# A change to a kernel

A Trainium2 kernel in raw Bass. Each change is traced through the code before it is run; then its result is given, and at the end why.

## The inputs

The reference program's inputs, by name, type and shape:

~~~text
L0_attn_x: float32 [16, 512, 256]
L0_attn_Wq: float32 [256, 256]
L0_attn_bq: float32 [256]
L0_attn_Wk: float32 [256, 256]
L0_attn_bk: float32 [256]
L0_attn_Wv: float32 [256, 256]
L0_attn_bv: float32 [256]
L0_attn_Wo: float32 [256, 256]
L0_ffn_router_w: float32 [8, 256]
L0_ffn_router_b: float32 [8]
L0_ffn_temperature: float32 [1]
L0_ffn_wg: float32 [8, 256, 512]
L0_ffn_wp: float32 [8, 256, 512]
L0_ffn_wo: float32 [8, 512, 256]
~~~

## The kernel

This version passes the check below. Parts that the changes do not touch are left out, as marked.

~~~python
from contextlib import ExitStack
import concourse.bass as bass
from concourse import mybir
ALU = mybir.AluOpType
ACT = mybir.ActivationFunctionType
AX_X = mybir.AxisListType.X
F32 = mybir.dt.float32
U32 = mybir.dt.uint32
BF16 = mybir.dt.bfloat16
P = 128
NEG = -1.0e9
LN_EPS = 1e-5
Q_PART = (0, 0, 1, 0, 2, 1)
# ... lines 14 to 65 stand in the diff
        return sum(jobs_in(i, bank) for i in range(b)) + jobs_before(b, name, arg) + 1
    ahead = jobs_in(0, bank) + jobs_in(1, bank) - 2 * jobs_in(2, bank)
    return b * jobs_in(2, bank) + (ahead + jobs_before(2, name, arg) + 1)
def build(nc, x, Wq, bq, Wk, bk, Wv, bv, Wo, router_w, router_b, temperature, wg, wp, wo, out, dbg=None):
    B, N, E = x.shape
    H, D = 16, E // 16
    NE, _, FF = wg.shape
    KT = E // P
    TT = N // P
    GROUPS, GH = 4, 4
    STEP = GH * TT
    UNITS = GROUPS * STEP
# ... lines 78 to 82 left out
    BATCH_TILES = B * TT
    SCALE = float(D) ** -0.5
    J = BATCH_TILES
    TOP = 2
    REGION = B * N + P
    MIN_TILES = TOP * B * N // P
    NT = (TOP * B * N + NE * (P - 1)) // P
# ... lines 90 to 95 stand in the diff
    with ExitStack() as ctx:
        def sb(name, shape, dt):
# ... lines 98 to 100 left out
        def sem(name):
            return ctx.enter_context(nc.semaphore(name))
# ... lines 103 to 106 left out
        stacks = sb("stacks", [P, 2, H, N], BF16)
# ... lines 108 to 112 left out
        xc = sb("xc", [P, KT, N], F32)
# ... lines 114 to 118 left out
        attc = sb("attc", [P, KT, N], F32)
        xres = sb("xres", [P, TT, E], F32)
        srow = sb("srow", [P, TOP, TT, ROW], F32)
        xn = srow[:, 0, :, 0:E]
# ... lines 123 to 137 left out
        wvT = sb("wvT", [P, KT, E], F32)
        woT = sb("woT", [P, KT, E], F32)
# ... lines 140 to 190 left out
        slots_d = nc.dram_tensor("slots_scratch", (NE * REGION + (NT - MIN_TILES + 1) * P, ROW), F32, kind="Internal").ap()
# ... lines 192 to 207 left out
        ln_done = [sem("ln1_done"), sem("ln2_done")]
# ... lines 209 to 213 left out
        job_full = [sem("job_full0"), sem("job_full1")]
        job_read = [sem("job_read0"), sem("job_read1")]
# ... lines 216 to 222 left out
        base_set = sem("base_set")
        base_stored = sem("base_stored")
# ... lines 225 to 227 left out
        part_max_set, col_max_set = sem("part_max_set"), sem("col_max_set")
# ... lines 229 to 236 left out
        table_set = sem("table_set")
        pads_set = sem("pads_set")
# ... lines 239 to 245 stand in the diff
        tinT_full, tinT_read = sem("tinT_full"), sem("tinT_read")
        g_full, g_read = sem("g_full"), sem("g_read")
# ... lines 248 to 255 left out
        def is_reg(v):
            return not isinstance(v, int)
        def wait(eng, s, v):
            if is_reg(v) or v > 0:
                eng.wait_ge(s, v)
        def wait_apart(eng, s, v):
            wait(eng, s, v)
            if is_reg(v):
                eng.sem_inc(passed, 1)
        def here(b, who):
            return True if is_reg(b) else present(b, who)
        def over_batches(eng, body):
            for b in range(3):
                body(b)
            with eng.Fori(3, B - 1) as b:
# ... lines 271 to 280 stand in the diff
        def _(pe):
            def mm(o, l, r, start=True, stop=True):
                return nc.tensor.matmul(o, l, r, start=start, stop=stop)
            pe.wait_ge(ident_set, 3)
            pe.wait_ge(w_loaded, 16 * 4)
            for m in range(4):
                for e in range(KT):
# ... lines 288 to 295 left out
            pe.wait_ge(w_copied, 7)
            for e in range(KT):
# ... lines 298 to 307 stand in the diff
                    rows16 = o[0:3 * GH, :].bitcast(BF16)
                    for t in range(TT):
                        last = nc.tensor.transpose(rows16[:, t * P:(t + 1) * P],
                                                   mxparts[:, arg % 2, t, :, :].rearrange("p i h -> p (i h)"), identb[:, :])
                elif name in ("q_proj", "k_proj"):
# ... lines 313 to 328 stand in the diff
                        last = nc.tensor.transpose(o[:, t * P:(t + 1) * P], xin[:, t, arg * P:(arg + 1) * P], ident[:, :])
                elif name == "out_rows":
                    bb = b if arg == 0 else b - 1
                    pe.wait_ge(o_read, bb * GROUPS + arg + 1)
# ... lines 333 to 361 stand in the diff
                        last = mm(o[:, 0:NE], ones[:, :], ex[:, t, :], t == 0, t == TT - 1)
                elif name == "ranks":
                    pe.wait_ge(sel_set, b - 1)
# ... lines 365 to 371 stand in the diff
                if s == 0:
                    pe.wait_ge(stack_placed[g], (b + 1) * 16 * 2 * PAIRS)
                    if not is_reg(b) and b == 0:
                        pe.wait_ge(edges_placed, 16 * 7)
                wait(pe, s1_read, n - 1)
                mm(s1[:, s % 2, :], qst[0:MAX_ROW, h, t * P:(t + 1) * P], kst[0:MAX_ROW, h, :]).then_inc(s1_full, 1)
            def score_keys(b, g, u):
                n = b * UNITS + g * STEP + u
# ... lines 380 to 382 left out
                wait(pe, exp_done, n - {0: 1, 1: 4, 2: 4}.get(u, 3) + 1)
                mm(s2[:, u % 3, :], kst[0:SROWS, h, t * P:(t + 1) * P], qst[0:SROWS, h, :]).then_inc(s2_full, 1)
            def weigh_values(b, g, t):
                pe.wait_ge(exp_done, b * UNITS + g * STEP + GH * (t + 1))
                if t == 0:
                    wait(pe, o_read, b * GROUPS + g)
                    name = ("v_proj", g // 2)
                    vb = b
                    wait(pe, job_read[bank_of(*name)], filled(vb, *name))
# ... lines 392 to 395 left out
            def body(b):
                for step in range(GROUPS):
                    g2 = (step + 2) % GROUPS
                    b2 = b if step >= 2 else b - 1
                    g3 = (step + 1) % GROUPS
                    b3 = b if step >= 3 else b - 1
                    do2 = here(b, "cur" if step >= 2 else "prev")
                    do3 = here(b, "cur" if step >= 3 else "prev")
                    for s in range(STEP):
                        if here(b, "cur"):
                            score_max(b, step, s)
                        if do2:
                            score_keys(b2, g2, s)
                        if s == 2 and do3:
# ... lines 410 to 417 stand in the diff
                for t in range(TT):
                    last = nc.tensor.transpose(s1[:, e, t * P:(t + 1) * P], xin[:, t, e * P:(e + 1) * P], ident[:, :])
                last.then_inc(w_turned, 1)
            for qk in range(2):
                w = (wqT, wkT)[qk]
                pe.wait_ge(w_copied, 11)
                for e in range(KT):
                    last = mm(misc[:, qk, :], w[:, e, 0:P], xc[:, e, :], e == 0, e == KT - 1)
# ... lines 426 to 429 left out
            def turn_in(i):
                pe.wait_ge(tin_loaded, 16 * (i + 1))
                wait(pe, tinT_read, i)
# ... lines 433 to 435 left out
            def up(i, w, o, expert, full, read):
                pe.wait_ge(tinT_read, i + 1)
                wait(pe, read, i)
# ... lines 439 to 442 left out
            def turn_hidden(i):
                pe.wait_ge(h_set, i + 1)
                wait(pe, hT_read, i)
# ... lines 446 to 448 left out
            def down(i, expert):
                pe.wait_ge(hT_read, i + 1)
                wait(pe, y_read, i)
# ... lines 452 to 481 left out
        def _(act):
# ... lines 483 to 499 left out
            copy(rwT[:, :, :], s1[:, 0, 0:KT * NE].rearrange("p (k n) -> p k n", k=KT)).then_inc(w_copied, 1)
# ... lines 501 to 503 left out
            for e in range(KT):
                act.wait_ge(w_turned, 10 + e)
                copy(xc[:, e, :], s1[:, e, :]).then_inc(w_copied, 1)
# ... lines 507 to 509 left out
            for qk in range(2):
                act.wait_ge(w_turned, 12 + qk)
                project_out(qk, 0, misc[:, qk, :], qk32[:, qk, 0, :])
                project_out(qk, 0, misc[:, qk, :], parts[:, 0, qk, 0, :]).then_inc(w_copied, 1)
            def job(b, name, arg):
                bank = bank_of(name, arg)
                src = misc[:, bank, :]
                wait_job(act, b, name, arg)
                if name == "max_rows":
                    bb = b if same_batch(arg) else b - 1
                    pg, pb = (arg - 1) % GROUPS, (bb if arg else bb - 1)
                    wait(act, max_placed[pg], (pb + 1) * 16 * 3)
                    last = copy(mrows[:, :], src[0:3 * GH, :].bitcast(BF16)[:, 0:N])
                elif name in ("q_proj", "k_proj"):
                    qk = 0 if name == "q_proj" else 1
                    n = b if arg else b + 1
                    wait(act, parts_set[arg], 2 * n)
                    project_out(qk, arg, src, qk32[:, qk, arg, :])
                    for g in (2 * arg, 2 * arg + 1):
                        wait(act, stack_placed[g], n * 16 * 2 * PAIRS)
# ... lines 530 to 546 stand in the diff
                last.then_inc(job_read[bank], 1)
            def exps(b, g, u):
                n = b * UNITS + g * STEP + u
                t = u // GH
                act.wait_ge(s2_full, n + 1)
                if u % GH == 0:
                    wait(act, pv_part, (b * GROUPS + g) * TT + t - 1)
                nc.scalar.activation(prob[:, t % 2, u % GH, :], s2[:, u % 3, :], ACT.Exp).then_inc(exp_done, 1)
            def outputs(b, g):
# ... lines 556 to 559 left out
                it = pb + 1 if pg else pb
                if is_reg(n) or n > 0:
# ... lines 562 to 579 stand in the diff
                for step in range(GROUPS):
                    g2 = (step + 2) % GROUPS
                    b2 = b if step >= 2 else b - 1
                    g3 = (step + 1) % GROUPS
                    b3 = b if step >= 3 else b - 1
                    for s in range(STEP):
                        if here(b, "cur" if step >= 2 else "prev"):
                            exps(b2, g2, s)
                        if s == 3 and here(b, "cur" if step >= 3 else "prev"):
# ... lines 589 to 595 stand in the diff
                if not last:
                    act.wait_ge(g_full, i + 1)
                    wait(act, h_set, i)
                    nc.scalar.activation(gsb[:, :], s1[:, 0, :], ACT.Relu).then_inc(g_read, 1)
                if not first:
                    act.wait_ge(hT_full, i)
                    wait(act, y_full, i - 1)
# ... lines 603 to 609 left out
        def _(dve):
# ... lines 611 to 617 left out
            def ln_statistics(which, src, b, tiles):
                if 0 in tiles:
                    wait(dve, ln_done[which], b * TT)
                for t in tiles:
                    nc.vector.bn_stats(stats[:, which, t, :], src[:, t, :]).then_inc(ln_stats[which], 1)
            def ln_means(which, b):
                for t in range(TT):
                    wait_apart(dve, ln_stats[which], b * TT + t + 1)
                    nc.vector.bn_aggr(mv[:, which, t, :], stats[:, which, t, :]).then_inc(ln_mean[which], 1)
            def ln_apply(which, dst, src, b, tiles):
                dve.wait_ge(ln_rstd[which], b + 1)
                for t in tiles:
                    nc.vector.tensor_scalar(dst[:, t, :], src[:, t, :], mv[:, which, t, 0:1], rstd[:, which, t:t + 1],
                                            ALU.subtract, ALU.mult).then_inc(ln_done[which], 1)
            def job(b, name, arg):
                bank = bank_of(name, arg)
                src = misc[:, bank, :]
                wait_job(dve, b, name, arg)
                if name == "v_proj":
                    wait(dve, pv_part, ((b - 1) * GROUPS + 2 * arg + 2) * TT)
                    last = nc.vector.tensor_tensor(
# ... lines 639 to 641 left out
                        .broadcast_to([P, TT, 8, D]), ALU.add)
                elif name == "out_rows":
                    bb = b if arg == 0 else b - 1
                    rows = src.rearrange("p (t h d) -> p t h d", t=TT, h=GH)
                    pa, it = (arg - 1) % GROUPS, (b - 1 if arg == 1 else b)
                    if is_reg(b) or b > 1 or (arg, b) not in ((0, 0),):
                        wait(dve, job_read[bank_of("out_rows", pa)], filled(it, "out_rows", pa))
# ... lines 649 to 657 stand in the diff
                        rden[:, :, :].unsqueeze(3).broadcast_to([P, TT, GH, D]), ALU.mult)
                elif name == "att_out":
                    if arg == 0:
                        dve.wait_ge(xres_loaded, 16 * b)
                    last = nc.vector.tensor_tensor(xres[:, 2 * arg:2 * arg + 2, :],
                                                   src.rearrange("p (t e) -> p t e", t=2),
                                                   xres[:, 2 * arg:2 * arg + 2, :], ALU.add)
                elif name == "router":
                    last = tt(sc[:, :, :], src[:, 0:TT * NE].rearrange("p (t n) -> p t n", t=TT), per_expert(rbb[:, :]),
                              ALU.add)
                elif name == "ranks":
                    tt(slotf[:, :, :], src[:, 0:TT * NE].rearrange("p (t n) -> p t n", t=TT),
                       per_expert(next_slot[:, :]), ALU.add).then_inc(slotf_set, 1)
                    dve.wait_ge(slotf_set, b - 1)
                    last = tt(next_slot[:, :], next_slot[:, :], src[:, TT * NE:(TT + 1) * NE], ALU.add)
                last.then_inc(job_read[bank], 1)
            routed = [0]
            ROUTE_LINKS = 29
            def route(n, at):
                def link(ins):
# ... lines 678 to 741 stand in the diff
                    link(red(posf[:, :, :], sel[:, :, :, :], AX_X, ALU.add))
                    nc.vector.tensor_copy(sidx[:, :, :], posf[:, :, :]).then_inc(srow_set, 1)
                    assert routed[0] == ROUTE_LINKS
            def maxima(b, g, s):
                n = b * UNITS + g * STEP + s
                if s == 0:
                    wait(dve, mparts_set, b * GROUPS + g - 1)
# ... lines 749 to 751 left out
            def body(b):
                for step in range(GROUPS):
                    for s in range(STEP):
                        if here(b, "cur"):
                            maxima(b, step, s)
                        at = (step, s)
                        if here(b, "next"):
# ... lines 759 to 762 left out
                            if at == (0, 9):
                                ln_means(0, b + 1)
# ... lines 765 to 785 stand in the diff
            ln_statistics(0, xin, 0, range(TT))
            ln_means(0, 0)
            ln_apply(0, xin, xin, 0, range(TT))
# ... lines 789 to 799 left out
            wait(dve, job_read[bank_of("ranks", 0)], filled(B + 1, "ranks", 0))
# ... lines 801 to 821 left out
            def turn_out(i):
                dve.wait_ge(tinT_full, i + 1)
                nc.vector.tensor_copy(meta[:, 0, :], tin[:, E:E + 2]).then_inc(meta_taken, 1)
                nc.vector.tensor_copy(tinT[:, :, :], s2[:, 2, 0:KT * P].rearrange("p (k n) -> p k n", k=KT))\
                    .then_inc(tinT_read, 1)
            def tile(i, first=False, last=False):
                if not last:
                    dve.wait_ge(p_full, i + 1)
                    dve.wait_ge(g_read, i + 1)
                    wait(dve, hT_full, i)
# ... lines 832 to 834 left out
                if not first:
                    dve.wait_ge(y_full, i)
                    wait(dve, y_added, 16 * (i - 1))
                    nc.vector.tensor_copy(yidx[:, :], meta[:, 2, 0:1]).then_inc(y_read_meta, 1)
                    ts(ysb[:, :], s2[:, 1, 0:E], meta[:, 2, 1:2], None, ALU.mult).then_inc(y_read, 1)
# ... lines 840 to 858 left out
        def _(pool):
# ... lines 860 to 867 left out
            nc.gpsimd.memset(edge[:, K_LAST, N - 1:N], 1.0).then_inc(edge_set, 1)
# ... lines 869 to 871 left out
            nc.gpsimd.memset(edge[:, Q_LAST, N - 1:N], NEG).then_inc(edge_set, 1)
            def rsqrt(which, b):
                wait_apart(pool, ln_mean[which], TT * (b + 1))
                nc.gpsimd.tensor_scalar(varp[:, which, :], mv[:, which, :, 1], LN_EPS, None, ALU.add)\
                    .then_inc(ln_varp[which], 1)
                wait_apart(pool, ln_varp[which], b + 1)
                nc.gpsimd.tensor_tensor(rstd[:, which, :], varp[:, which, :], nhalf[:, :], ALU.pow)\
                    .then_inc(ln_rstd[which], 1)
# ... lines 880 to 885 left out
            def split_qk(b, m, qk):
                n = 4 * b + 2 * m + qk
                if is_reg(n) or n > 0:
                    if qk == 1:
                        wait_apart(pool, parts_set[m], 2 * b + 1)
                    elif m == 1:
                        wait_apart(pool, parts_set[0], 2 * b + 2)
                    else:
                        wait_apart(pool, parts_set[1], 2 * b)
                hi, mid, lo = (parts[:, m, qk, i, :] for i in range(3))
                split_rest(qk32[:, qk, m, :], hi, mid, lo, rest[:, :], split_step, parts_set[m], n)
            def split_max(b, g):
                n = GROUPS * b + g
                value = mx[:, g % 2, :, :]
                hi, mid, lo = (mxparts[:, g % 2, :, i, :] for i in range(3))
                if is_reg(n) or n > 1:
                    pg, it = {0: (2, b - 1), 1: (3, b), 2: (0, b), 3: (1, b)}[g]
                    wait_apart(pool, job_full[bank_of("max_rows", pg)], filled(it, "max_rows", pg))
                wait_apart(pool, mparts_set, n)
                wait_apart(pool, s1_read, b * UNITS + STEP * (g + 1))
                nc.gpsimd.tensor_copy(hi, value).then_inc(mhigh_set, 1)
                wait_apart(pool, mhigh_set, n + 1)
                split_rest(value, hi, mid, lo, mxleft[:, :, :], msplit_step, mparts_set, n)
            pool.wait_ge(const_set, 2)
            rsqrt(0, 0)
            for qk in range(2):
                pool.wait_ge(w_copied, 12 + qk)
                split_qk(0, 0, qk)
            def scatter(n, c):
                if c == 0:
# ... lines 916 to 950 stand in the diff
            nc.gpsimd.affine_select(out=lower[:, :], in_=ones[:, :], compare_op=ALU.is_gt, fill=0.0, base=0,
                                    pattern=[[1, P]], channel_multiplier=-1).then_inc(route_const, 1)
            nc.gpsimd.memset(chosen[:, :, :], 0.0).then_inc(route_const, 1)
            for o, pattern, base, mult in (
                    (srow[:, 0, :, E], [[P, TT]], -N, 1), (srow[:, 1, :, E], [[P, TT]], -N, 1),
# ... lines 956 to 958 left out
                    (padrow[:, E:E + 1], [[1, 1]], B * N, 1)):
# ... lines 960 to 967 left out
            def add(i):
# ... lines 969 to 971 left out
                nc.gpsimd.indirect_dma_start(out, bass.IndirectOffsetOnAxis(ap=yidx[:, :], axis=0), ysb[:, :], None,
                                             compute_op=ALU.add).then_inc(y_added, 16)
            pool.wait_ge(base_stored, 16 * (B + 1))
# ... lines 975 to 979 left out
        def _(sp):
            def rows(t, b):
                return t[bass.ds(b * N, N), :].rearrange("(t p) e -> p t e", p=P)
# ... lines 983 to 985 left out
            sp.dma_start(xin[:, :, :], rows(x_flat, 0)).then_inc(x_loaded, 16)
# ... lines 987 to 993 left out
            with nc.allow_non_contiguous_dma("rows for all partitions"):
                sp.dma_start(bvb[:, :], bv.unsqueeze(0).broadcast_to([P, E])).then_inc(small_loaded, 16)
# ... lines 996 to 1003 left out
            def place_stack(b, g):
                m, half = g // 2, g % 2
                wait_apart(sp, parts_set[m], 2 * (b + 1))
                wait_apart(sp, s2_full, (b - 1) * UNITS + (g + 1) * STEP)
                for qk, (dst, pick) in enumerate(((qst, Q_PART), (kst, K_PART))):
                    for c in range(PAIRS):
                        sp.dma_start(dst[c * D:(c + 1) * D, GH * g:GH * (g + 1), :],
                                     parts[64 * half:64 * half + 64, m, qk, pick[c], :]).then_inc(stack_placed[g], 16)
            def place_max(b, g):
                it = b + 1 if g == 3 else b
                wait_apart(sp, job_read[bank_of("max_rows", g)], filled(it, "max_rows", g))
                for i in range(3):
                    sp.dma_start(qst[MAX_ROW + i:MAX_ROW + i + 1, GH * g:GH * (g + 1), :],
                                 mrows[GH * i:GH * (i + 1), :]).then_inc(max_placed[g], 16)
            def body(b):
                if here(b, "next"):
                    if is_reg(b) or b > 0:
                        wait_apart(sp, job_full[bank_of("x_cols", 1)], filled(b - 1, "x_cols", 1))
                    else:
                        sp.wait_ge(w_turned, 11)
                    sp.dma_start(xin[:, :, :], rows(x_flat, b + 1)).then_inc(x_loaded, 16)
                if here(b, "cur"):
# ... lines 1026 to 1047 stand in the diff
            sp.wait_ge(iota_set, IOTAS)
            for i in range(8):
                sp.dma_start(slots_d[NE * REGION + i * P:NE * REGION + (i + 1) * P, :], padrow[:, :]).then_inc(beyond_placed, 16)
            sp.dma_start(out[B * N:B * N + P, :], padrow[:, 0:E]).then_inc(base_stored, 16)
# ... lines 1052 to 1058 stand in the diff
            def load_tile(i):
                if is_reg(i) or i > 0:
                    wait_apart(sp, tinT_full, i)
                    wait_apart(sp, meta_taken, i)
                slot = sp.value_load(tabu[0:1, 0, bass.ds(i, 1)], min_val=0, max_val=slots_d.shape[0] - P)
                sp.dma_start(tin[:, :], slots_d[bass.ds(slot, P), :]).then_inc(tin_loaded, 16)
# ... lines 1065 to 1067 left out
            sp.wait_ge(base_stored, 16 * (B + 1))
# ... lines 1069 to 1088 left out
~~~

## The check

Each version is built for the chip and then run in the instruction-level simulator with its race detector on. The run must end, and the outputs must be finite and agree with the reference within bounds. A version can fail by a data race, a semaphore race, a deadlock, NaN or inf, wrong values, a read of memory that it has not written, or a refusal by the build. The simulator fills memory that was never written with NaN and refuses most reads of bytes that still belong to an earlier tile.

## Change 1, to the kernel above

~~~diff
--- before.py
+++ after.py
@@ -14,52 +14,50 @@
 K_PART = (0, 1, 0, 2, 0, 1)
 PAIRS = len(Q_PART)
 MISC = [
-    (0, 3, "max_rows", 3, "act", "prev"),
-    (0, 4, "q_proj", 1, "act", "cur"),
-    (0, 6, "k_proj", 1, "act", "cur"),
-    (0, 8, "col_sums", 0, "act", "routed"),
-    (0, 9, "out_rows", 1, "dve", "prev"),
-    (1, 2, "col_sums", 1, "act", "routed"),
-    (1, 3, "max_rows", 0, "act", "cur"),
-    (1, 5, "v_proj", 0, "dve", "cur"),
-    (1, 9, "out_rows", 2, "dve", "prev"),
-    (1, 12, "col_sums", 2, "act", "routed"),
-    (2, 3, "max_rows", 1, "act", "cur"),
-    (2, 4, "v_proj", 1, "dve", "cur"),
-    (2, 5, "x_cols", 0, "act", "next"),
-    (2, 6, "ranks", 0, "dve", "routed"),
-    (2, 7, "x_cols", 1, "act", "next"),
-    (2, 9, "out_rows", 3, "dve", "prev"),
-    (2, 10, "q_proj", 0, "act", "next"),
-    (2, 11, "k_proj", 0, "act", "next"),
-    (2, 12, "att_cols", 0, "act", "prev"),
-    (2, 13, "att_cols", 1, "act", "prev"),
-    (3, 0, "att_out", 0, "dve", "prev"),
-    (3, 1, "att_out", 1, "dve", "prev"),
-    (3, 3, "max_rows", 2, "act", "cur"),
-    (3, 9, "out_rows", 0, "dve", "cur"),
-    (3, 11, "xn_cols", 0, "act", "prev"),
-    (3, 12, "xn_cols", 1, "act", "prev"),
-    (3, 14, "router", 0, "dve", "prev"),
+    ("q_proj", 1, 0, "act", "cur", (0, 1, 3, 4)),
+    ("xn_cols", 0, 1, "act", "routed", (5,)),
+    ("xn_cols", 1, 0, "act", "routed", (7,)),
+    ("max_rows", 3, 1, "act", "prev", (7,)),
+    ("router", 0, 1, "dve", "routed", (9,)),
+    ("k_proj", 1, 0, "act", "cur", (9, 11, 12, 13)),
+    ("out_rows", 1, 1, "dve", "prev", (11,)),
+    ("v_proj", 0, 0, "dve", "cur", (15, 17, 19, 21)),
+    ("col_sums", 0, 1, "act", "routed", (21,)),
+    ("max_rows", 0, 1, "act", "cur", (23,)),
+    ("out_rows", 2, 1, "dve", "prev", (25,)),
+    ("v_proj", 1, 0, "dve", "cur", (29, 31, 33, 35)),
+    ("col_sums", 1, 1, "act", "routed", (32,)),
+    ("max_rows", 1, 1, "act", "cur", (35,)),
+    ("x_cols", 0, 1, "act", "next", (37,)),
+    ("x_cols", 1, 0, "act", "next", (38,)),
+    ("out_rows", 3, 1, "dve", "prev", (39,)),
+    ("q_proj", 0, 0, "act", "next", (41, 43, 44, 45)),
+    ("col_sums", 2, 1, "act", "routed", (43,)),
+    ("att_cols", 0, 1, "act", "prev", (45,)),
+    ("att_cols", 1, 1, "act", "prev", (47,)),
+    ("k_proj", 0, 0, "act", "next", (47, 48, 49, 51)),
+    ("att_out", 0, 1, "dve", "prev", (52, 53, 55, 56)),
+    ("ranks", 0, 0, "dve", "routed", (54,)),
+    ("att_out", 1, 0, "dve", "prev", (57, 59, 60, 61)),
+    ("out_rows", 0, 1, "dve", "cur", (58,)),
+    ("max_rows", 2, 1, "act", "cur", (60,)),
 ]
 def same_batch(arg):
     return arg < 3
 def present(b, who):
     return {"cur": b < 16, "prev": 0 < b < 17, "next": b < 15, "routed": b > 1}[who]
 def bank_of(name, arg):
-    return [(n, a) for _, _, n, a, _, _ in MISC].index((name, arg)) % 2
+    return next(bank for n, a, bank, _, _, _ in MISC if (n, a) == (name, arg))
 def jobs_before(b, name, arg):
     n = 0
-    for i, (_, _, other, a, _, who) in enumerate(MISC):
-        if who == "next" and (other, a) == (name, arg) and not present(b, who):
-            raise ValueError("no such job")
+    for other, a, bank, _, who, _ in MISC:
         if (other, a) == (name, arg):
             return n
-        if i % 2 == bank_of(name, arg) and present(b, who):
+        if bank == bank_of(name, arg) and present(b, who):
             n += 1
     raise ValueError(name)
 def jobs_in(b, bank):
-    return sum(1 for i, j in enumerate(MISC) if i % 2 == bank and present(b, j[5]))
+    return sum(1 for _, _, bk, _, who, _ in MISC if bk == bank and present(b, who))
 def filled(b, name, arg):
     bank = bank_of(name, arg)
     if isinstance(b, int):
@@ -90,6 +88,8 @@
     ROW = E + 2
     ITERS = 3
     IOTAS = 9
+    ROUTE_START = 12
+    PERIOD = 11
     FT = FF // P
     assert out.shape[0] == B * N + P
     assert (B, TT, KT, H) == (16, 4, 2, 16)
@@ -239,7 +239,7 @@
         pad_placed = sem("pad_placed")
         beyond_placed = sem("beyond_placed")
         srow_set = sem("srow_set")
-        srow_placed = sem("srow_placed")
+        srow_placed = [sem("srow_placed0"), sem("srow_placed1")]
         up_loaded = sem("up_loaded")
         down_loaded = sem("down_loaded")
         tin_loaded = sem("tin_loaded")
@@ -271,10 +271,12 @@
                 body(b)
             for b in range(B - 1, B + 2):
                 body(b)
-        def jobs(b, step, slot, engine=None, late=0):
-            at = STEP * step + slot - late
-            return [(n, a) for st, sl, n, a, e, who in MISC
-                    if STEP * st + sl == at and engine in (None, e) and here(b, who)]
+        def emptied(b, at, engine):
+            return [(n, a) for n, a, _, e, who, places in MISC
+                    if places[-1] + 1 == at and e == engine and here(b, who)]
+        def wait_other(eng, sems, b, name, arg, bank):
+            if bank_of(name, arg) != bank:
+                wait(eng, sems[bank_of(name, arg)], filled(b, name, arg))
         def wait_job(eng, b, name, arg):
             wait(eng, job_full[bank_of(name, arg)], filled(b, name, arg))
         @block.tensor
@@ -298,10 +300,11 @@
                 last = nc.tensor.transpose(s1[:, 0, e * NE:(e + 1) * NE], rw[:, e * P:(e + 1) * P], ident[0:NE, 0:NE])
             last.then_inc(w_turned, 1)
             pe.wait_ge(w_copied, 9)
-            def job(b, name, arg):
+            def job(b, name, arg, piece, pieces):
                 bank = bank_of(name, arg)
                 o = misc[:, bank, :]
-                wait(pe, job_read[bank], filled(b, name, arg) - 1)
+                if piece == 0:
+                    wait(pe, job_read[bank], filled(b, name, arg) - 1)
                 if name == "max_rows":
                     bb = b if same_batch(arg) else b - 1
                     pe.wait_ge(mparts_set, bb * GROUPS + arg + 1)
@@ -313,16 +316,16 @@
                     w = wqT if name == "q_proj" else wkT
                     bx = b if arg else b + 1
                     xb = b if arg == 0 else b - 1
-                    if is_reg(b) or xb >= 0:
-                        wait(pe, job_read[bank_of("x_cols", 0)], filled(xb, "x_cols", 0))
-                        wait(pe, job_read[bank_of("x_cols", 1)], filled(xb, "x_cols", 1))
+                    if piece == 0 and (is_reg(b) or xb >= 0):
+                        for k in range(KT):
+                            wait_other(pe, job_read, xb, "x_cols", k, bank)
+                    half, e = slice(piece // KT * (N // 2), (piece // KT + 1) * (N // 2)), piece % KT
+                    last = mm(o[:, half], w[:, e, arg * P:(arg + 1) * P], xc[:, e, half], e == 0, e == KT - 1)
+                elif name == "v_proj":
+                    t = piece
                     for e in range(KT):
-                        last = mm(o, w[:, e, arg * P:(arg + 1) * P], xc[:, e, :], e == 0, e == KT - 1)
-                elif name == "v_proj":
-                    for t in range(TT):
-                        for e in range(KT):
-                            last = mm(o[:, t * P:(t + 1) * P], xc[:, e, t * P:(t + 1) * P],
-                                      wvT[:, e, arg * P:(arg + 1) * P], e == 0, e == KT - 1)
+                        last = mm(o[:, t * P:(t + 1) * P], xc[:, e, t * P:(t + 1) * P],
+                                  wvT[:, e, arg * P:(arg + 1) * P], e == 0, e == KT - 1)
                 elif name == "x_cols":
                     pe.wait_ge(ln_done[0], (b + 2) * TT)
                     for t in range(TT):
@@ -333,29 +336,28 @@
                     for t in range(TT):
                         last = nc.tensor.transpose(o[:, t * P:(t + 1) * P], o32[:, t * P:(t + 1) * P], ident[:, :])
                 elif name == "att_cols":
-                    wait(pe, job_read[bank_of("out_rows", 3)], filled(b, "out_rows", 3))
+                    wait_other(pe, job_read, b, "out_rows", 3, bank)
                     for t in range(TT):
                         last = nc.tensor.transpose(o[:, t * P:(t + 1) * P], att[:, t, arg * P:(arg + 1) * P], ident[:, :])
                 elif name == "att_out":
-                    for k in range(KT):
-                        wait(pe, job_read[bank_of("att_cols", k)], filled(b, "att_cols", k))
-                    for t in range(2):
-                        for k in range(KT):
-                            last = mm(o[:, t * E:(t + 1) * E], attc[:, k, (2 * arg + t) * P:(2 * arg + t + 1) * P],
-                                      woT[:, k, :], k == 0, k == KT - 1)
+                    if piece == 0:
+                        wait_other(pe, job_read, b, "att_cols", 1, bank)
+                    t, k = piece // KT, piece % KT
+                    last = mm(o[:, t * E:(t + 1) * E], attc[:, k, (2 * arg + t) * P:(2 * arg + t + 1) * P],
+                              woT[:, k, :], k == 0, k == KT - 1)
                 elif name == "xn_cols":
-                    pe.wait_ge(ln_done[1], b * TT)
+                    pe.wait_ge(ln_done[1], (b - 1) * TT)
                     for t in range(TT):
                         last = nc.tensor.transpose(o[:, t * P:(t + 1) * P], xn[:, t, arg * P:(arg + 1) * P], ident[:, :])
                 elif name == "router":
                     for k in range(KT):
-                        wait(pe, job_read[bank_of("xn_cols", k)], filled(b, "xn_cols", k))
+                        wait_other(pe, job_read, b, "xn_cols", k, bank)
                     for t in range(TT):
                         for k in range(KT):
                             last = mm(o[:, t * NE:(t + 1) * NE], xnc[:, k, t * P:(t + 1) * P], rwT[:, k, :],
                                       k == 0, k == KT - 1)
                 elif name == "col_sums":
-                    if not is_reg(b) and b == 2:
+                    if not is_reg(b) and b == 2 and arg == 0:
                         pe.wait_ge(route_const, 4)
                     pe.wait_ge(col_exp_set, (b - 2) * ITERS + arg + 1)
                     for t in range(TT):
@@ -365,7 +367,8 @@
                     mm(o[:, 0:(TT + 1) * NE], lower[:, :], chosen[:, :, :], True, False)
                     for t in range(1, TT + 1):
                         last = mm(o[:, t * NE:(TT + 1) * NE], ones[:, :], chosen[:, 0:TT + 1 - t, :], False, t == TT)
-                last.then_inc(job_full[bank], 1)
+                if piece == pieces - 1:
+                    last.then_inc(job_full[bank], 1)
             def score_max(b, g, s):
                 n = b * UNITS + g * STEP + s
                 h, t = GH * g + s // TT, s % TT
@@ -410,8 +413,9 @@
                             weigh_values(b3, g3, TT - 1)
                         if s in (6, 10, 14) and do2:
                             weigh_values(b2, g2, (s - 6) // 4)
-                        for name, arg in jobs(b, step, s):
-                            job(b, name, arg)
+                        for name, arg, _, _, who, places in MISC:
+                            if STEP * step + s in places and here(b, who):
+                                job(b, name, arg, places.index(STEP * step + s), len(places))
             pe.wait_ge(const_set, 2)
             for e in range(KT):
                 pe.wait_ge(ln_done[0], TT)
@@ -530,17 +534,15 @@
                     last = project_out(qk, arg, src, parts[:, arg, qk, 0, :])
                 elif name == "x_cols":
                     last_use = ("v_proj", 1)
-                    wait(act, job_full[bank_of(*last_use)], filled(b, *last_use))
+                    wait_other(act, job_full, b, *last_use, bank)
                     last = copy(xc[:, arg, :], src)
                 elif name == "att_cols":
                     if is_reg(b) or b > 1:
-                        prev = ("att_out", 1)
-                        wait(act, job_full[bank_of(*prev)], filled(b - 1, *prev))
+                        wait_other(act, job_full, b - 1, "att_out", 1, bank)
                     last = copy(attc[:, arg, :], src)
                 elif name == "xn_cols":
-                    if is_reg(b) or b > 1:
-                        prev = ("router", 0)
-                        wait(act, job_full[bank_of(*prev)], filled(b - 1, *prev))
+                    if is_reg(b) or b > 2:
+                        wait_other(act, job_full, b - 1, "router", 0, bank)
                     last = copy(xnc[:, arg, :], src)
                 elif name == "col_sums":
                     last = nc.scalar.activation(col_log[:, :], src[:, 0:NE], ACT.Ln)
@@ -562,18 +564,19 @@
                     wait(act, job_full[bank_of("out_rows", pg)], filled(it, "out_rows", pg))
                 copy(o32[:, :], pv[:, :]).then_inc(o_read, 1)
             def route(n, at):
-                it = at // 10
-                if it < ITERS:
-                    if at % 10 == 1:
+                at -= ROUTE_START
+                it = at // PERIOD
+                if 0 <= it < ITERS:
+                    if at % PERIOD == 1:
                         act.wait_ge(less_row_max, n * ITERS + it + 1)
                         nc.scalar.activation(ex[:, :, :], sc[:, :, :], ACT.Exp).then_inc(row_exp_set, 1)
-                    if at % 10 == 3:
+                    if at % PERIOD == 3:
                         act.wait_ge(row_sum_set, n * ITERS + it + 1)
                         nc.scalar.activation(row_log[:, :], row_red[:, :], ACT.Ln).then_inc(row_log_set, 1)
-                    if at % 10 == 7:
+                    if at % PERIOD == 7:
                         act.wait_ge(less_col_max, n * ITERS + it + 1)
                         nc.scalar.activation(ex[:, :, :], sc[:, :, :], ACT.Exp).then_inc(col_exp_set, 1)
-                elif at == 10 * ITERS + 1:
+                elif at == PERIOD * ITERS + 1:
                     act.wait_ge(balanced, n + 1)
                     nc.scalar.activation(gates[:, :, :], sc[:, :, :], ACT.Exp).then_inc(gates_set, 1)
             def body(b):
@@ -589,7 +592,7 @@
                             outputs(b3, g3)
                         if here(b, "routed"):
                             route(b - 2, STEP * step + s)
-                        for name, arg in jobs(b, step, s, "act", late=1):
+                        for name, arg in emptied(b, STEP * step + s, "act"):
                             job(b, name, arg)
             over_batches(act, body)
             def tile(i, first=False, last=False):
@@ -649,9 +652,7 @@
                     nc.vector.reciprocal(rden[:, :, :], rows[:, :, :, D]).then_inc(rden_set, 1)
                     dve.wait_ge(rden_set, bb * GROUPS + arg + 1)
                     if arg == 0 and (is_reg(bb) or bb > 0):
-                        prev = ("att_cols", 1)
-                        for k in range(KT):
-                            wait(dve, job_full[bank_of("att_cols", k)], filled(b, "att_cols", k))
+                        wait_other(dve, job_full, b, "att_cols", 1, bank)
                     last = nc.vector.tensor_tensor(
                         att[:, :, arg * GH * D:(arg + 1) * GH * D].rearrange("p t (h d) -> p t h d", h=GH),
                         rows[:, :, :, 0:D],
@@ -678,64 +679,66 @@
                     routed[0] += 1
                     ins.then_inc(route_chain, 1)
                     dve.wait_ge(route_chain, n * ROUTE_LINKS + routed[0])
+                at -= ROUTE_START
                 if at == 0:
                     routed[0] = 0
-                    wait(dve, job_read[bank_of("router", 0)], filled(n + 1, "router", 0))
+                    wait(dve, job_read[bank_of("router", 0)], filled(n + 2, "router", 0))
                     link(ts(sc[:, :, :], sc[:, :, :], tinv[:, 0:1], None, ALU.mult))
-                it = at // 10
-                if at % 10 == 0 and 0 < it <= ITERS:
+                it = at // PERIOD
+                if at % PERIOD == 0 and 0 < it <= ITERS:
                     wait(dve, job_read[bank_of("col_sums", it - 1)], filled(n + 2, "col_sums", it - 1))
                     last = tt(sc[:, :, :], sc[:, :, :], per_expert(col_log[:, :]), ALU.subtract)
                     if it < ITERS:
                         link(last)
                     else:
                         last.then_inc(balanced, 1)
-                if it < ITERS:
+                if 0 <= it < ITERS:
                     done = n * ITERS + it + 1
-                    if at % 10 == 0:
+                    if at % PERIOD == 0:
                         link(red(row_red[:, :], sc[:, :, :], AX_X, ALU.max))
                         tt(sc[:, :, :], sc[:, :, :], along(row_red[:, :]), ALU.subtract).then_inc(less_row_max, 1)
-                    if at % 10 == 2:
+                    if at % PERIOD == 2:
                         dve.wait_ge(row_exp_set, done)
                         red(row_red[:, :], ex[:, :, :], AX_X, ALU.add).then_inc(row_sum_set, 1)
-                    if at % 10 == 4:
+                    if at % PERIOD == 4:
                         dve.wait_ge(row_log_set, done)
                         link(tt(sc[:, :, :], sc[:, :, :], along(row_log[:, :]), ALU.subtract))
                         red(col_red[:, 0, :], sc[:, :, :].rearrange("p t e -> p e t"), AX_X, ALU.max)\
                             .then_inc(part_max_set, 1)
-                    if at % 10 == 6:
+                    if at % PERIOD == 6:
                         dve.wait_ge(col_max_set, done)
                         tt(sc[:, :, :], sc[:, :, :], per_expert(col_red[:, 1, :]), ALU.subtract).then_inc(less_col_max, 1)
-                if at == 28:
+                if at == 15:
+                    wait(dve, srow_placed[1], 16 * TT * n)
                     nc.vector.tensor_copy(srow[:, 1, :, 0:E], srow[:, 0, :, 0:E]).then_inc(srow_set, 1)
-                if at == 32:
+                if at == 35:
                     dve.wait_ge(gates_set, n + 1)
                     link(red(row_red[:, :], gates[:, :, :], AX_X, ALU.add))
                     link(ts(row_red[:, :], row_red[:, :], 1e-8, None, ALU.add))
                     link(nc.vector.reciprocal(row_red[:, :], row_red[:, :]))
                     link(tt(gates[:, :, :], gates[:, :, :], along(row_red[:, :]), ALU.mult))
-                if at in (33, 35):
-                    c = (at - 33) // 2
+                if at in (36, 38):
+                    c = (at - 36) // 2
                     if c:
                         link(nc.vector.scalar_tensor_tensor(out=gates[:, :, :], in0=sel[:, 0, :, :], scalar=-4.0,
                                                             in1=gates[:, :, :], op0=ALU.mult, op1=ALU.add))
                     link(red(topv[:, c, :], gates[:, :, :], AX_X, ALU.max))
                     link(tt(match[:, :, :], gates[:, :, :], along(topv[:, c, :]), ALU.is_equal))
-                if at in (34, 36):
-                    c = (at - 34) // 2
+                if at in (37, 39):
+                    c = (at - 37) // 2
                     link(tt(match[:, :, :], match[:, :, :], per_expert(rev[:, :]), ALU.mult))
                     link(red(row_red[:, :], match[:, :, :], AX_X, ALU.max))
                     link(tt(sel[:, c, :, :], along(row_red[:, :]), per_expert(rev[:, :]), ALU.is_equal))
-                if at == 37:
+                if at == 40:
                     tt(chosen[:, 0:TT, :], sel[:, 0, :, :], sel[:, 1, :, :], ALU.add).then_inc(sel_set, 1)
-                if at == 38:
+                if at == 41:
                     link(tt(row_red[:, :], topv[:, 0, :], topv[:, 1, :], ALU.add))
                     link(ts(row_red[:, :], row_red[:, :], 1e-8, None, ALU.add))
                     link(nc.vector.reciprocal(row_red[:, :], row_red[:, :]))
                     tt(srow[:, :, :, E + 1], topv[:, :, :], row_red[:, :].unsqueeze(1).broadcast_to([P, TOP, TT]),
                        ALU.mult).then_inc(srow_set, 1)
                     ts(srow[:, :, :, E], srow[:, :, :, E], float(N), None, ALU.add).then_inc(srow_set, 1)
-                if at == 40:
+                if at == 43:
                     dve.wait_ge(slotf_set, n + 1)
                     link(tt(sel[:, :, :, :], sel[:, :, :, :],
                             slotf[:, :, :].unsqueeze(1).broadcast_to([P, TOP, TT, NE]), ALU.mult))
@@ -765,21 +768,22 @@
                             if at in ((1, 7), (1, 11)):
                                 ln_apply(0, xin, xin, b + 1, ((0, 1) if s == 7 else (2, 3)))
                         if here(b, "prev"):
-                            if at in ((3, 3), (3, 4)):
-                                i = s - 3
+                            if at in ((3, 10), (3, 15)):
+                                i = (s - 10) // 5
                                 wait(dve, job_read[bank_of("att_out", i)], filled(b, "att_out", i))
                                 ln_statistics(1, xres, b - 1, (2 * i, 2 * i + 1))
-                            if at == (3, 5):
-                                ln_means(1, b - 1)
-                            if at == (3, 7):
-                                if is_reg(b) or b > 1:
-                                    dve.wait_ge(srow_placed, 16 * TOP * TT * (b - 1))
-                                    dve.wait_ge(base_set, b - 1)
+                        if here(b, "routed"):
+                            if at == (0, 0):
+                                ln_means(1, b - 2)
+                            if at == (0, 2):
+                                if is_reg(b) or b > 2:
+                                    dve.wait_ge(srow_placed[0], 16 * TT * (b - 2))
+                                    dve.wait_ge(base_set, b - 2)
                                     wait(dve, job_full[bank_of("xn_cols", 1)], filled(b - 1, "xn_cols", 1))
-                                ln_apply(1, xn, xres, b - 1, range(TT))
+                                ln_apply(1, xn, xres, b - 2, range(TT))
                         if here(b, "routed"):
                             route(b - 2, STEP * step + s)
-                        for name, arg in jobs(b, step, s, "dve", late=1):
+                        for name, arg in emptied(b, STEP * step + s, "dve"):
                             job(b, name, arg)
             dve.wait_ge(small_loaded, 16 * 12)
             dve.wait_ge(x_loaded, 16)
@@ -916,35 +920,35 @@
                     wait_apart(pool, srow_set, 4 * (n + 1))
                 for t in range(TT):
                     nc.gpsimd.indirect_dma_start(slots_d, bass.IndirectOffsetOnAxis(ap=sidx[:, c, t:t + 1], axis=0),
-                                                 srow[:, c, t, :], None).then_inc(srow_placed, 16)
+                                                 srow[:, c, t, :], None).then_inc(srow_placed[c], 16)
             def body(b):
                 for at in range(GROUPS * STEP):
-                    if here(b, "routed") and at in (5, 15, 25):
-                        wait_apart(pool, part_max_set, (b - 2) * ITERS + at // 10 + 1)
+                    if at == 1 and here(b, "routed"):
+                        rsqrt(1, b - 2)
+                    if at == 2 and here(b, "prev"):
+                        split_max(b - 1, 3)
+                    if at == 4 and here(b, "routed"):
+                        wait_apart(pool, ln_done[1], TT * (b - 1))
+                        nc.gpsimd.tensor_tensor(xres[:, :, :], xres[:, :, :], xn[:, :, :], ALU.add).then_inc(base_set, 1)
+                    if at in (6, 18) and here(b, "cur"):
+                        qk, name = ((0, "q_proj"), (1, "k_proj"))[(at - 6) // 12]
+                        wait_apart(pool, job_read[bank_of(name, 1)], filled(b, name, 1))
+                        split_qk(b, 1, qk)
+                    if at == 13 and here(b, "next"):
+                        rsqrt(0, b + 1)
+                    if at in (17, 28, 39) and here(b, "routed"):
+                        it = (at - ROUTE_START) // PERIOD
+                        wait_apart(pool, part_max_set, (b - 2) * ITERS + it + 1)
                         nc.gpsimd.partition_all_reduce(col_red[:, 1, :], col_red[:, 0, :], P, bass.bass_isa.ReduceOp.max)\
                             .then_inc(col_max_set, 1)
-                    if here(b, "routed") and at == 42:
-                        scatter(b - 2, 0)
-                        scatter(b - 2, 1)
-                    if at == 1 and here(b, "prev"):
-                        split_max(b - 1, 3)
-                    if at in (17, 33, 49) and here(b, "cur"):
+                    if at in (22, 33, 51) and here(b, "cur"):
                         split_max(b, at // STEP - 1)
-                    if at in (5, 7) and here(b, "cur"):
-                        qk, name = ((0, "q_proj"), (1, "k_proj"))[(at - 5) // 2]
-                        wait_apart(pool, job_read[bank_of(name, 1)], filled(b, name, 1))
-                        split_qk(b, 1, qk)
-                    if at == 10 and here(b, "next"):
-                        rsqrt(0, b + 1)
-                    if at in (50, 52) and here(b, "next"):
-                        qk, name = ((0, "q_proj"), (1, "k_proj"))[(at - 50) // 2]
+                    if at in (47, 53) and here(b, "next"):
+                        qk, name = ((0, "q_proj"), (1, "k_proj"))[(at - 47) // 6]
                         wait_apart(pool, job_read[bank_of(name, 0)], filled(b, name, 0))
                         split_qk(b + 1, 0, qk)
-                    if at == 51 and here(b, "prev"):
-                        rsqrt(1, b - 1)
-                    if at == 56 and here(b, "prev"):
-                        wait_apart(pool, ln_done[1], TT * b)
-                        nc.gpsimd.tensor_tensor(xres[:, :, :], xres[:, :, :], xn[:, :, :], ALU.add).then_inc(base_set, 1)
+                    if at in (57, 61) and here(b, "routed"):
+                        scatter(b - 2, 0 if at == 57 else 1)
             nc.gpsimd.memset(ones[:, :], 1.0).then_inc(route_const, 1)
             nc.gpsimd.memset(padrow[:, :], 0.0).then_inc(route_const, 1)
             pool.wait_ge(route_const, 2)
@@ -1026,22 +1030,22 @@
                     place_stack(b, 1)
                 if here(b, "prev"):
                     place_max(b - 1, 3)
+                if here(b, "routed"):
+                    wait_apart(sp, base_set, b - 1)
+                    sp.dma_start(rows(out, b - 2), xres[:, :, :]).then_inc(base_stored, 16)
                 if here(b, "cur"):
                     place_stack(b, 2)
                     place_max(b, 0)
-                    place_stack(b, 3)
-                    place_max(b, 1)
                 if here(b, "prev"):
                     wait_apart(sp, base_stored, 16 * b)
                     sp.dma_start(xres[:, :, :], rows(x_flat, b - 1)).then_inc(xres_loaded, 16)
+                if here(b, "cur"):
+                    place_stack(b, 3)
+                    place_max(b, 1)
                 if here(b, "next"):
                     place_stack(b + 1, 0)
                 if here(b, "cur"):
                     place_max(b, 2)
-                if here(b, "prev"):
-                    wait_apart(sp, ln_done[1], TT * b)
-                    wait_apart(sp, base_set, b)
-                    sp.dma_start(rows(out, b - 1), xres[:, :, :]).then_inc(base_stored, 16)
             place_stack(0, 0)
             sp.dma_start(wgs[:, :, :], wg.rearrange("n (k p) f -> p (n k) f", p=P)).then_inc(up_loaded, 16)
             sp.dma_start(wps[:, :, :], wp.rearrange("n (k p) f -> p (n k) f", p=P)).then_inc(up_loaded, 16)
@@ -1052,7 +1056,8 @@
             over_batches(sp, body)
             sp.wait_ge(s2_full, B * UNITS)
             sp.dma_start(wos, wo.rearrange("n (f p) e -> p (n f) e", p=P)).then_inc(down_loaded, 16)
-            sp.wait_ge(srow_placed, 16 * TOP * TT * B)
+            for c in range(TOP):
+                sp.wait_ge(srow_placed[c], 16 * TT * B)
             sp.wait_ge(pad_placed, 16 * NE)
             sp.wait_ge(beyond_placed, 16 * 8)
             sp.wait_ge(table_set, 1)
~~~

### Trace

**Step 1. Inventory, in diff order.**
- `MISC`: entries become (name, arg, bank, engine, who, places). Banks of `misc` are explicit and matmul jobs are cut into pieces.
- `bank_of`, `jobs_before`, `jobs_in`: read the bank field.
- `ROUTE_START = 12`, `PERIOD = 11`. `srow_placed` is split in two.
- `emptied` replaces `jobs(..., late=1)`. `wait_other` skips same-bank waits.
- PE `job`: pieces, xn_cols and router moved to "routed", the `ln_done[1]` target changed.
- ACT jobs: `wait_other` guards on `xc`, `attc`, `xnc`. ACT `route` is shifted.
- DVE: `route` is renumbered, and second layer-norm means and apply move to the next trip.
- Pool `body`: new places, with scatters at 57 and 61.
- - SP: the store of `xres` is moved to the next trip, earlier in the body, and the tail waits on both `srow_placed`.

**Step 2. Does MISC order equal issue order in each bank?** `filled` counts by list order.
Bank 0: q_proj1 0-4, xn_cols1 7, k_proj1 9-13, v_proj0 15-21, v_proj1 29-35, x_cols1 38, q_proj0 41-45, k_proj0 47-51, ranks 54, att_out1 57-61.
Bank 1: xn_cols0 5, max_rows3 7, router 9, out_rows1 11, col_sums0 21, max_rows0 23, out_rows2 25, col_sums1 32, max_rows1 35, x_cols0 37, out_rows3 39, col_sums2 43, att_cols 45 and 47, att_out0 52-56, out_rows0 58, max_rows2 60.
Both rise without overlap. Each piece group is therefore alone in its bank.

**Step 3. Can a second piece's start flag spoil a sum?** In q_proj, pieces 0-3 finish columns 0-255 and pieces 4-7 do 256-511; q_proj has only four places.
The bound on `places.index` gives pieces 0..3 for four places. So `piece // KT`, with KT = 2 (asserted), gives halves 0,0,1,1 and e = 0,1,0,1. The "0-3" above is corrected to pieces 0-1 and 2-3.
The Trainium skill's page on PSUM says that a first matmul clears written-bits over the bank, not data. The first half is already complete, so nothing is lost.
v_proj has four pieces for TT = 4. att_out has four, t = 0,0,1,1. All columns are covered.

**Step 4. Do the dropped same-bank waits leave holes?**
- q_proj1 at b needs `xc` from x_cols of b-1. x_cols0 (bank 1) is waited through `wait_other`. x_cols1 (bank 0) precedes it in its own bank, so `filled - 1` covers it.
- x_cols0's copy waits for v_proj1 in bank 0, and x_cols1's own fill comes later on PE, whose matmuls complete in order.
- The router waits for xn_cols1 by name, and its own-bank wait covers max_rows3, hence xn_cols0.
- att_out0 has both att_cols in its bank. att_out1 is issued after it.
- `attc` overwrite: att_out1 of b-1 is waited by name and att_out0 of b-1 through bank 1.
These close on the counted order of Step 2.

**Step 5. Layer norm 2 across trips.** Statistics run at 58 and 63, after att_out is emptied at 57 and 62. At trip 2, `ln_means(1, 0)` runs at 0, pool `rsqrt(1, 0)` at 1, and the apply at 2 waits `ln_rstd[1] >= 1`.
PE xn_cols waits `(b - 1) * TT` = 4, which is exactly that apply's count. The next statistics wait `ln_done[1] >= (b - 1) * TT`, also 4 at trip 2.
For `xn` reuse at trip 3, `srow_placed[0] >= 64`, `base_set >= 1` and xn_cols1 of trip 2 are waited. All three readers are covered.

**Step 6. `xres` on SP.** The store at trip 2 waits `base_set >= 1`, which pool raises at 4. The load then waits `base_stored >= 32`: the pad row's 16 plus this store's 16. All increments issued so far are required, so no partial fill can meet it. Over trips 2..17 there are 16 stores, and the final 16 * 17 is met.

**Step 7. ACT and DVE route for one iteration.** With shift 12, the row steps of iteration 0 lie at 12, 13, 14, 15, 16. The column part is set at 16, pool reduces at 17, DVE subtracts at 18, ACT exps at 19, PE sums at 21, ACT logs at 22, and DVE reads at 23.
Iterations 1 and 2 add 11 and 22: PE at 32 and 43, pool at 28 and 39, DVE at 34 and 45. Everything is produced before it is awaited. The gates exp is at 46 and DVE takes it at 47.
Link count: 1 + 3 + 3 + 2 + 4 + 5 + 6 + 3 + 2 = 29, matching `ROUTE_LINKS`.

**Step 8. Route tail against the ranks job.** `if at == 40` sets `sel_set` at place 40 + 12 = 52. PE issues ranks at 54 behind `pe.wait_ge(sel_set, b - 1)`; that is met.
The result is taken on DVE by job "ranks", which does `.then_inc(slotf_set, 1)`. Its place follows from `places[-1] + 1 == at`: 54 + 1 = 55.
The consumer is `if at == 43:` then `dve.wait_ge(slotf_set, n + 1)`. After `at -= ROUTE_START`, 43 is raw place 43 + 12 = 55. Both fall on place 55. Which comes first on the DVE stream?
The DVE body prints `route(b - 2, STEP * step + s)` and only then `for name, arg in emptied(b, STEP * step + s, "dve"): job(b, name, arg)`. Route is first.

**Step 9. Numbers.** Trip b = 2, n = 0, step 3, s = 7. DVE reaches `wait_ge(slotf_set, 1)`. The first increment of `slotf_set` is in job "ranks" at b = 2, further down the same DVE stream, and that job's own `wait_ge(slotf_set, b - 1)` = 1 confirms that its increment is the first.
Could an earlier value suffice? At trip 3 the need is 2 while one ranks job has run, so the lag repeats.
In the old schedule ranks sat at 2*16 + 6 = 38 and was emptied at 39, with the wait at 40. The new numbers lost that one place.
DVE thus waits for itself, and no other printed engine raises `slotf_set`.

**Step 10. What stops with it.** Pool's scatter at 57 waits `srow_set >= 4`, but the fourth increment is behind the blocked wait. att_out1 and out_rows0 are never emptied, so PE stalls on `job_read`. SP and ACT then stall too.

**Step 11. Remaining places, briefly.** `srow[:, 1]` is copied at 27 behind `srow_placed[1] >= 64 * n`. The router writes `sc` at 10, after the previous gates exp that DVE awaited through `gates_set`. Pool's `split_qk` at 6, 18, 47 and 53 follows the emptyings at 5, 14, 46 and 52. No race was found that would be met earlier.

**Step 12. Weighing.** The self-wait on `slotf_set` at place 55 of trip 2 holds on every schedule, because it rests on program order within one engine. The forecast is that the run never ends and is reported as a deadlock.

Verdict before the run: it deadlocks (chance of passing: 3 in 100).

### Result

The version deadlocked.

~~~text
DeadlockException: Deadlock detected!
simulate(): machine quiescent with 14 timeline(s) still parked — deadlock:
  Core 0: DVE waits for an instruction of its own.
  The program has branches, so an instruction said to be still to come may never run.
  Core 0: DVE is stuck at I-5511 (TensorTensor, kernel.py:743): slotf_set (Sem165) is 0 and must be >= 1. DVE I-5517 (TensorTensor, kernel.py:670) would add 1, but comes 3 instructions after this wait, on the same engine; 4 more instructions would add to it.
  Core 0: ACT is stuck at I-3962 (Activation, kernel.py:5
~~~

## Trying a fix

Steps 8 and 9 found this fault. The DVE wait at I-5511 on `slotf_set` (0, needs 1) stands in route at place 55. The ranks job's increment, I-5517, is also at place 55 but comes later on DVE, 3 instructions after the wait.

~~~diff
--- before.py
+++ after.py
@@ -739,5 +739,5 @@
                        ALU.mult).then_inc(srow_set, 1)
                     ts(srow[:, :, :, E], srow[:, :, :, E], float(N), None, ALU.add).then_inc(srow_set, 1)
-                if at == 43:
+                if at == 44:
                     dve.wait_ge(slotf_set, n + 1)
                     link(tt(sel[:, :, :, :], sel[:, :, :, :],
~~~

The wait moves to place 56, after ranks is emptied at 55, and still precedes Pool's scatter at 57 and the end of the trip. Place 44 has period index 4, outside ITERS = 3, so no other route branch fires. Link order and the total of 29 stay, as does the fourth `srow_set` increment. The main risk is a fault in the left-out lines or in the cross-trip reordering that the deadlock hid. Chance of passing: 82 in 100.

The patched version passed the check.

The run confirms the cause and the cure, though not on a chip. The wait now follows ranks' emptying, and no wait is added. The patch gives up one place of lead: `sidx` is set at 56, one place before scatter 0 at 57. The printed lines suggest another place to mend: ranks at 53, after k_proj0's last piece at 51 and `sel_set` at 52. No run tested that.

## Why change 1 failed

An engine cannot pass a wait whose first sufficient increment stands later in its own stream; within a place, the DVE body issues route before the emptied jobs. Before the change ranks was emptied at 38 + 1 = 39 and the wait stood at 40. A chip would hang too: the Trainium skill's page on TensorE calls VectorE's queue strict FIFO, and its hang page lists unsatisfiable semaphore waits as a cause.

The trace in hindsight. The forecast was right, by the reported cause. Steps 8 and 9 decided it.

Step 10 gives the wrong reason in "att_out1 and out_rows0 are never emptied, so PE stalls on `job_read`". In trip 2 neither is even filled. By the printed lines, PE stops at place 57: filling att_out1 in bank 0 needs ranks emptied, and ranks is stuck behind DVE's wait.

Step 5 miscounts in "All three readers are covered". `xn` has four: xn_cols, the Pool add, scatter 0 and DVE's copy into `srow[:, 1]`. The copy is covered through `srow_set` and `srow_placed[0]`.

The patched version's pass settles the doubts of steps 2 to 7 and 11 for the simulator only.

To carry over. When a schedule table and a step counter with its own offset are renumbered together, convert each same-engine wait and the increment that it needs to absolute places. The increment must come first in the engine's stream: in an earlier trip, at an earlier place or, if the places coincide, issued earlier.
